# A change to a kernel

A Trainium2 kernel in raw Bass. Each change is traced through the code before it is run; then its result is given, and at the end why.

## The inputs

From the reference program:

~~~python
kernel_name = 'mk_xattn_ffn_d1_seqx_r8_934b3d'
~~~

The reference program's inputs, by name, type and shape:

~~~text
x: float32 [64, 64, 128]
ctx_1024: float32 [64, 64, 128]
L0_xattn_Wq: float32 [128, 128]
L0_xattn_bq: float32 [128]
L0_xattn_Wk: float32 [128, 128]
L0_xattn_bk: float32 [128]
L0_xattn_Wv: float32 [128, 128]
L0_xattn_bv: float32 [128]
L0_xattn_Wo: float32 [128, 128]
L0_xattn_bo: float32 [128]
L0_ffn_shared_w1: float32 [256, 128]
L0_ffn_shared_w2: float32 [128, 256]
L0_ffn_expert_w1: float32 [8, 256, 128]
L0_ffn_expert_w2: float32 [8, 128, 256]
L0_ffn_router_w: float32 [8, 128]
L0_ffn_ln_gamma: float32 [128]
L0_ffn_ln_beta: float32 [128]
~~~

## The kernel

This version passes the check below. Parts that the changes do not touch are left out, as marked.

~~~python
from contextlib import ExitStack
import concourse.bass as bass
from concourse import mybir
ALU = mybir.AluOpType
ACT = mybir.ActivationFunctionType
X = mybir.AxisListType.X
F32 = mybir.dt.float32
F16 = mybir.dt.float16
BF16 = mybir.dt.bfloat16
I32 = mybir.dt.int32
P = 128
D = 128
S = 64
HEADS, HD = 16, 8
QUADS = HEADS // 4
TILE = 128
CH = 256
NB = CH // S
EXPERTS = 8
FE = 256
BLOCKS = EXPERTS + 1
LN_EPS = 1e-5
VW = HD + 1
LNE = 4.1588830833596715
ROW = 2 * D + 4
GATE, TOKEN = 2 * D, 2 * D + 1
def block_program(nc, x_in, ctx_in, wts_in, ffn_in, out):
    TOKENS = out.shape[0]
    NCH = TOKENS // CH
    NT = TOKENS // TILE
    SLOTS = -(-((TOKENS + EXPERTS * (TILE - 1)) // TILE) // 8) * 8
    STEPS = SLOTS // 2
    ROWBUFS = 6
    assert (STEPS - 8) % ROWBUFS == 0
# ... lines 35 to 41 stand in the diff
            return stack.enter_context(nc.sbuf_tensor(name, shape, dt))
        def sem(name):
            return stack.enter_context(nc.semaphore(name))
# ... lines 45 to 56 left out
        w_abs = sb("w_abs", [P, WB, 2, FE])
# ... lines 58 to 60 left out
        ones = sb("ones", [P, P])
        thr1 = sb("thr1", [P, WB, FE])
        thr2 = sb("thr2", [P, WB, D])
        s1 = sb("s1", [P, BLOCKS * 2])
# ... lines 65 to 69 left out
        c_t = sb("c_t", [P, NCH, CH])
        x_res = sb("x_res", [P, 2, 2, D])
# ... lines 72 to 75 left out
        negmean = sb("negmean", [P, 2, 2])
        nmr = sb("nmr", [P, 2, 2])
        minus_half = sb("minus_half", [P, 2])
# ... lines 79 to 86 stand in the diff
        sel = sb("sel", [P, HEADS // 2, 2, S], BF16)
        e_t = sb("e_t", [P, 2, 2, 4, 2, S])
        rden = sb("rden", [P, HEADS])
        attn = sb("attn", [P, 2, 2, HEADS, HD])
        attnT = sb("attnT", [P, CH])
# ... lines 92 to 108 left out
        before = sb("before", [P, P], BF16)
# ... lines 110 to 148 left out
        banks = [stack.enter_context(nc.psum_tensor(f"bank{i}", [P, 512], F32)) for i in range(8)]
        A = banks[0:2]
        ST = banks[2:4]
        AV = banks[4]
        M0, M1, M2 = banks[5:8]
        XT = (banks[0], banks[7])
        F1 = ((banks[1], banks[2]), (banks[3], banks[4]))
        YY = (banks[5], banks[6])
        wts_loaded = sem("wts_loaded")
# ... lines 158 to 165 stand in the diff
        rows_free = sem("rows_free")
        out_stored = [sem("out_stored0"), sem("out_stored1")]
        consts = sem("consts")
        k_zeroed = sem("k_zeroed")
# ... lines 170 to 172 left out
        w_abs_done = sem("w_abs_done")
        w_sums_done = sem("w_sums_done")
        thr_done = sem("thr_done")
        weights_done = sem("weights_done")
# ... lines 177 to 183 left out
        q_lo_done, k_lo_done = sem("q_lo_done"), sem("k_lo_done")
        v_done = sem("v_done")
        a_done = [sem("a_done0"), sem("a_done1")]
        max_done = [sem("max_done0"), sem("max_done1")]
        negmax_turned = sem("negmax_turned")
        negmaxT_ready = sem("negmaxT_ready")
        st_done = [sem("st_done0"), sem("st_done1")]
        e_done = [sem("e_done0"), sem("e_done1")]
        av_done = sem("av_done")
        rden_done = sem("rden_done")
        attn_done = sem("attn_done")
        attn_turned = sem("attn_turned")
        attnT_ready = sem("attnT_ready")
# ... lines 197 to 205 left out
        shifted_done = sem("shifted_done")
# ... lines 207 to 209 left out
        dest_done = sem("dest_done")
# ... lines 211 to 230 left out
        g32_done = sem("g32_done")
        f2_done = sem("f2_done")
        parts_done = sem("parts_done")
# ... lines 234 to 244 stand in the diff
            return M1[64 * hp:64 * hp + 64, 0:CH].rearrange("p (x d) -> p x d", d=HD)
        def v_part(r, hp, lo=0, hi=HD):
            return v_t[64 * hp:64 * hp + 64, r].rearrange("p b pr hp d -> p hp (b pr) d")[:, hp, :, lo:hi]
        def has(j):
            return 0 <= j < NCH
        GROUPS = ((0, 1), (1, 4), (4, 8), (8, NCH))
# ... lines 251 to 262 left out
        def _(sp):
            def load_x(g):
                lo, hi = GROUPS[g]
                sp.dma_start(x_all[:, lo:hi].rearrange("p c t d -> p (c t d)"), x_in[:, lo * CH:hi * CH]).then_inc(x_loaded[g], 16)
            def load_c(g):
                lo, hi = GROUPS[g]
                sp.dma_start(c_t[:, lo:hi].rearrange("p c n -> p (c n)"), ctx_in[:, lo * CH:hi * CH]).then_inc(c_loaded[g], 16)
            def load_ffn_weights(g):
                sp.dma_start(w_in[:, 3 * g:3 * g + 3].rearrange("p e l f -> p (e l f)"),
                             ffn_in[:, 3 * g * 2 * FE:(3 * g + 3) * 2 * FE]).then_inc(ffn_w_loaded[g], 16)
            load_x(0)
            sp.dma_start(wts[:, :], wts_in).then_inc(wts_loaded, 16)
            load_c(0)
# ... lines 276 to 309 stand in the diff
                    sp.dma_start(by_expert[e * TOKENS:e * TOKENS + TILE], zeros[:, :]).then_inc(region_cleared, 16)
            def body(c, r, k):
                if k == 0:
                    load_x(3)
                    load_c(3)
# ... lines 315 to 324 stand in the diff
            sp.wait_ge(scattered[1], NCH * 16)
            def body(u, m, k):
                if k >= 2:
                    sp.wait_ge(h_turned, u - 1)
                    carry_waits(sp)
                sp.wait_ge(rows_free, u + 1)
                carry_waits(sp)
                for i in range(2):
                    row = sp.value_load(tab[0:1, 0, bass.ds(u * 2 + i, 1)], min_val=0, max_val=EXPERTS * TOKENS - TILE)
                    sp.dma_start(in_rows[:, m, i, :], by_expert[bass.ds(row, TILE), :]).then_inc(rows_loaded[m % 2], 16)
            steps(sp, body)
            for r in range(2):
                sp.wait_ge(out_stored[r], STEPS * 16)
        @block.gpsimd
        def _(pool):
# ... lines 340 to 364 left out
            for o, pat, base, cm in iotas:
                last = nc.gpsimd.iota(o, pattern=pat, base=base, channel_multiplier=cm, allow_small_or_imprecise_dtypes=True)
            last.then_inc(consts, 1)
            def x_scale(c, r, k):
                pool.wait_ge(stats_done, c + 1)
                if k >= 2:
                    pool.wait_ge(xn_ready, c - 1)
                nc.gpsimd.tensor_tensor(rstd[:, r], veps[:, r], minus_half[:, :], ALU.pow).then_inc(rstd_done, 1)
                pool.wait_ge(rstd_done, c * 2 + 1)
# ... lines 374 to 383 stand in the diff
                if k >= 1:
                    pool.wait_ge(n2_done, c * 2)
# ... lines 386 to 439 left out
        def _(pe):
            mm, tr = nc.tensor.matmul, nc.tensor.transpose
            def turn_x(c, r, k):
# ... lines 443 to 445 left out
                for i in range(2):
                    last = tr(M0[:, i * P:(i + 1) * P], xn[:, r, i, :], ident[:, :])
                last.then_inc(x_turned, 1)
            def proj_q(c, r):
                pe.wait_ge(xT_ready, c + 1)
                mm(M0[:, 0:CH], wT[:, 0, :], xT[:, r, :], start=True, stop=True).then_inc(q_proj, 1)
            def proj_k(c, k, before_it):
                pe.wait_ge(c_loaded[group_of(k)], 16)
                before_it()
                mm(M1[:, 0:CH], wT[:, 1, :], c_t[:, c], start=True, stop=True).then_inc(k_proj, 1)
            def proj_v(c, before_it):
                before_it()
                for b in range(NB):
                    src = c_t[:, c, b * S:(b + 1) * S]
                    for hp in range(2):
# ... lines 461 to 476 stand in the diff
                before_it()
# ... lines 478 to 484 stand in the diff
                for pr in range(4):
                    pair = 4 * hh + pr
                    q, m = pair // 2, (pair % 2) * 2
                    mm(ST[hh][:, pr * 128:(pr + 1) * 128], sel[:, pair].rearrange("p a b -> p (a b)"), negmaxT[:, i, :],
                       start=True, stop=False, skip_group_check=True)
# ... lines 490 to 496 stand in the diff
                for hh in range(2):
                    pe.wait_ge(e_done[hh], T + 1)
                pe.wait_ge(v_done, T // 2 * 2 + 2)
                if T >= 1:
                    pe.wait_ge(attn_done, T)
                for pair in range(HEADS // 2):
                    for b in range(2):
                        last = mm(AV[64 * b:64 * b + 64, pair * 2 * VW:(pair + 1) * 2 * VW], e_t[:, i, pair // 4, pair % 4, b, :],
                                  v_t[:, r, 2 * i + b, pair].rearrange("p a b -> p (a b)"), start=True, stop=True,
                                  skip_group_check=True)
                last.then_inc(av_done, 1)
            def turn_attn(c, r, before_it):
                pe.wait_ge(attn_done, (c + 1) * 2)
                before_it()
                carry_waits(pe)
                for i in range(2):
                    last = tr(M1[:, i * P:(i + 1) * P], attn[:, r, i].rearrange("p a b -> p (a b)"), ident[:, :])
                last.then_inc(attn_turned, 1)
            def proj_o(c, before_it):
                pe.wait_ge(attnT_ready, c + 1)
                before_it()
                for i in range(2):
                    last = mm(M0[:, i * P:(i + 1) * P], attnT[:, i * P:(i + 1) * P], woT[:, :], start=True, stop=True)
                last.then_inc(y_done, 1)
            def turn_n2(c, r, before_it):
                pe.wait_ge(n2_done, (c + 1) * 2)
                before_it()
                for i in range(2):
                    last = tr(M1[:, i * P:(i + 1) * P], rows[:, r, i, 0:D], ident[:, :])
                last.then_inc(n2_turned, 1)
            def route(c, before_it):
                pe.wait_ge(hT_ready, c + 1)
                before_it()
                for i in range(2):
                    last = mm(M2[:, i * EXPERTS:(i + 1) * EXPERTS], hT32[:, i * TILE:(i + 1) * TILE], rwT[:, :],
                              start=True, stop=True)
                last.then_inc(logits_done, 1)
            def count(c, k, before_it):
                pe.wait_ge(onehot_done, c + 1)
                if k >= 3:
                    pe.wait_ge(seen_done, c)
                before_it()
                mm(M2[:, 0:EXPERTS], before[:, :], onehot_b[:, 0, :], start=True, stop=False)
                mm(M2[:, 0:EXPERTS], ones_b[:, :], seen[:, :], start=False, stop=True)
                mm(M2[:, EXPERTS:2 * EXPERTS], before[:, :], onehot_b[:, 1, :], start=True, stop=False)
# ... lines 542 to 547 stand in the diff
                for n in range(2):
                    mm(bank[:, FE:FE + D], ones[:, :], w_abs[:, e % WB, 1, n * D:(n + 1) * D], start=(n == 0), stop=(n == 1),
                       skip_group_check=True)
                for n in range(2):
                    last = mm(bank[:, FE + D + n:FE + D + n + 1], w_abs[:, e % WB, 0, n * P:(n + 1) * P], ones[:, 0:1], start=True, stop=True,
                              skip_group_check=True)
                last.then_inc(w_sums_done, 1)
# ... lines 555 to 562 left out
            proj_k(1, 1, lambda: pe.wait_ge(k_lo_done, 1))
            mm(M2[:, 0:D], bv_col[:, 0:1].to_broadcast([P, P]), woT[:, :], start=True, stop=True).then_inc(bv_proj, 1)
            for e in range(3):
                sums(e, (ST[0], ST[1], AV)[e])
            proj_v(0, lambda: (pe.wait_ge(q_lo_done, 2), pe.wait_ge(k_lo_done, 2)))
            turn_x(2, 0, 2)
            proj_q(2, 0)
            proj_k(2, 2, lambda: pe.wait_ge(v_done, 2))
            for e in range(3, 6):
# ... lines 572 to 638 stand in the diff
            mm(M2[:, 0:EXPERTS], ones_b[:, :], seen[:, :], start=True, stop=True).then_inc(counts_done, 1)
            pe.wait_ge(attn_done, NT)
            def experts_of(u):
                return [pe.value_load(tab[0:1, 1, bass.ds(u * 2 + i, 1)], min_val=0, max_val=EXPERTS - 1) for i in range(2)]
            def turn_h(u, m, k):
                r = m % 2
                pe.wait_ge(rows_loaded[m % 2], twos(u, m % 2, 0) * 2)
                if k >= 2:
                    pe.wait_ge(h32_done, u - 1)
                for i in range(2):
                    last = tr(XT[r][:, i * TILE:(i + 1) * TILE], in_rows[:, m, i, 0:D], ident[:, :])
                last.then_inc(h_turned, 1)
            def layer1(u, r, k, experts):
# ... lines 652 to 654 left out
                for c in range(2):
                    for n, h in enumerate((h_hi, h_lo)):
                        last = mm(F1[r][0][:, c * CH:(c + 1) * CH], t1[:, 0, c, :], h[:, r, :], start=(n == 0), stop=(n == 1))
                last.then_inc(f1_done, 1)
                for i, e in enumerate(experts):
                    for c in range(2):
                        for n, h in enumerate((h_hi, h_lo)):
                            last = mm(F1[r][1][:, c * CH + i * TILE:c * CH + (i + 1) * TILE],
# ... lines 663 to 665 left out
            def layer2(u, r, k, experts):
                if k >= 2:
                    pe.wait_ge(o_done, u - 1)
                for w in range(2):
                    pe.wait_ge(g32_done, u * 2 + 1 + w)
                    for i, e in enumerate(experts):
                        o = YY[r][:, (2 * w + i) * D:(2 * w + i + 1) * D]
                        for c in range(2):
                            wt = t2[:, 0, c, :] if w == 0 else t2[:, bass.ds(e + 1, 1), c, :].rearrange("p a b -> p (a b)")
                            last = mm(o, g32[:, r, w, c, i * TILE:(i + 1) * TILE], wt, start=(c == 0), stop=(c == 1))
# ... lines 676 to 693 left out
        def _(act):
            fn = nc.scalar.activation
            def normalise(c, r, k):
# ... lines 697 to 699 left out
                for i in range(2):
                    last = fn(xn[:, r, i, :], x_all[:, c, i, :], ACT.Identity, bias=nmr[:, r, i:i + 1], scale=rstd[:, r, i:i + 1])
                last.then_inc(xn_ready, 1)
            def keep_xT(c, r, k):
                act.wait_ge(x_turned, c + 1)
                if k >= 2:
                    act.wait_ge(q_proj, c - 1)
                fn(xT[:, r, :], M0[:, 0:CH], ACT.Copy).then_inc(xT_ready, 1)
            def abs_and_sign(e):
                act.wait_ge(ffn_w_loaded[e // 3], 16)
                if e >= WB:
                    act.wait_ge(w_sums_done, e - WB + 1)
                    act.wait_ge(weights_done, e - WB + 1)
                fn(w_abs[:, e % WB].rearrange("p a b -> p (a b)"), w_in[:, e].rearrange("p a b -> p (a b)"), ACT.Abs)
                fn(w_sign[:, e % WB].rearrange("p a b -> p (a b)"), w_in[:, e].rearrange("p a b -> p (a b)"), ACT.Sign).then_inc(w_abs_done, 1)
            def q_hi(c, r, k):
                act.wait_ge(q_proj, c + 1)
# ... lines 717 to 728 stand in the diff
                if k >= 2:
                    act.wait_ge(av_done, (c - 1) * 2)
                for hp in range(2):
                    fn(v_part(r, hp), v_sums(hp), ACT.Copy).then_inc(v_done, 1)
            def keep_negmaxT(T, i, k):
                act.wait_ge(negmax_turned, T + 1)
                if k >= 1:
                    for hh in range(2):
                        act.wait_ge(st_done[hh], T - 1)
                fn(negmaxT[:, i, :], M2[:, :].bitcast(BF16)[:, 0:P], ACT.Copy).then_inc(negmaxT_ready, 1)
            def exponentials(T, i, k, hh):
                act.wait_ge(st_done[hh], T + 1)
                if k >= 2:
                    act.wait_ge(av_done, T - 1)
                fn(e_t[:, i, hh].rearrange("p a b c -> p (a b c)"), ST[hh][:, :], ACT.Exp, bias=lne_col, scale=SCALE).then_inc(e_done[hh], 1)
            def keep_attnT(c):
                act.wait_ge(attn_turned, c + 1)
                fn(attnT[:, :], M1[:, 0:CH], ACT.Copy).then_inc(attnT_ready, 1)
            def keep_hT(c):
                act.wait_ge(n2_turned, c + 1)
                fn(hT32[:, :], M1[:, 0:CH], ACT.Identity, bias=ln_col[:, 1:2], scale=ln_col[:, 0:1]).then_inc(hT_ready, 1)
# ... lines 750 to 759 left out
            for e in range(3):
                abs_and_sign(e)
            keep_v(0, 0, 0)
            normalise(2, 0, 2)
            keep_xT(2, 0, 2)
            q_hi(2, 0, 2)
            k_hi(2, 0, 2)
            for e in range(3, 6):
                abs_and_sign(e)
# ... lines 769 to 803 stand in the diff
                if k >= 2:
                    act.wait_ge(h_done, u - 1)
                fn(h32[:, r, :], XT[r][:, 0:CH], ACT.Identity, bias=ln_col[:, 1:2], scale=ln_col[:, 0:1]).then_inc(h32_done, 1)
            def silus(u, r, k, experts):
# ... lines 808 to 810 left out
                for c in range(2):
                    last = fn(g32[:, r, 0, c, :], F1[r][0][:, c * CH:(c + 1) * CH], ACT.Silu, scale=s1[:, c:c + 1])
                last.then_inc(g32_done, 1)
                act.wait_ge(f1_done, u * 2 + 2)
                for i, e in enumerate(experts):
                    for c in range(2):
                        last = fn(g32[:, r, 1, c, i * TILE:(i + 1) * TILE], F1[r][1][:, c * CH + i * TILE:c * CH + (i + 1) * TILE],
# ... lines 818 to 829 left out
        def _(dve):
# ... lines 831 to 845 left out
            def x_moments(c, r, k):
                dve.wait_ge(x_loaded[group_of(k)], 16)
                for i in range(2):
                    v.bn_stats(stats[:, i, :], x_all[:, c, i, :]).then_inc(st_chain, 1)
            def x_aggregate(c, r, k):
                if k >= 2:
                    dve.wait_ge(rstd_done, (c - 1) * 2)
                for i in range(2):
                    dve.wait_ge(st_chain, c * 4 + 1 + i)
                    carry_waits(dve)
                    v.bn_aggr(mv[:, r, i, :], stats[:, i, :]).then_inc(st_chain, 1)
            def x_eps(c, r):
                dve.wait_ge(st_chain, c * 4 + 4)
                v.tensor_scalar(negmean[:, r], mv[:, r, :, 0], -1.0, None, ALU.mult)
                v.tensor_scalar(veps[:, r], mv[:, r, :, 1], LN_EPS, None, ALU.add).then_inc(stats_done, 1)
# ... lines 861 to 864 left out
            def q_lo(c, r):
                dve.wait_ge(q_hi_done, c + 1)
                v.scalar_tensor_tensor(qk_hl[:, r, 0, 1, :], M0[:, 0:CH], b_col[:, 0:1], qk_hl[:, r, 0, 0, :],
                                       ALU.add, ALU.subtract).then_inc(q_lo_done, 1)
            def k_lo(c, r):
                dve.wait_ge(k_hi_done, c + 1)
                v.scalar_tensor_tensor(qk_hl[:, r, 1, 1, :], M1[:, 0:CH], b_col[:, 1:2], qk_hl[:, r, 1, 0, :],
                                       ALU.add, ALU.subtract).then_inc(k_lo_done, 1)
            def maxima(T, i, k, hh):
                dve.wait_ge(a_done[hh], T + 1)
                if k >= 1:
                    dve.wait_ge(negmax_turned, T - 1)
                v.tensor_reduce(negmax[:, i, 8 * hh:8 * hh + 8], A[hh][:, :].rearrange("p (a b) -> p a b", b=S),
                                X, ALU.max, negate=True).then_inc(max_done[hh], 1)
# ... lines 879 to 907 left out
            def normalise2(c, r):
                dve.wait_ge(rstd2_done, c + 1)
                for i in range(2):
                    v.tensor_scalar(rows[:, r, i, 0:D], rows[:, r, i, D:2 * D], mv2[:, i, 0:1], rstd2[:, i:i + 1],
                                    ALU.subtract, ALU.mult).then_inc(n2_done, 1)
# ... lines 913 to 934 left out
            def gate_sum(c):
                dve.wait_ge(expo_done, c + 1)
                v.tensor_reduce(expsum[:, :], expo[:], X, ALU.add).then_inc(gate_chain, 1)
            def gate(c, r):
                dve.wait_ge(gate_chain, c + 1)
                v.reciprocal(rows[:, r, :, GATE], expsum[:, :]).then_inc(row_done, 1)
            def place_pick(c):
                dve.wait_ge(pos_done, c + 1)
                v.tensor_tensor(pos8m[:], M2[:, 0:2 * EXPERTS].rearrange("p (a b) -> p a b", a=2), onehot_b[:],
                                ALU.mult).then_inc(place_chain, 1)
            def place_rows(c, r):
                dve.wait_ge(place_chain, c + 1)
                with nc.allow_low_precision(reason="whole numbers below 2 ** 24"):
                    v.tensor_reduce(dest[:, r, :], pos8m[:], X, ALU.add).then_inc(dest_done, 1)
# ... lines 949 to 959 stand in the diff
                dve.wait_ge(w_abs_done, e + 1)
                if e >= 2:
                    dve.wait_ge(weights_done, e - 1)
                over1, over2 = w_over[:, o, 0, :], w_over[:, o, 1, :].rearrange("p (c d) -> p c d", d=D)
                sign2 = w_sign[:, j, 1, :].rearrange("p (c d) -> p c d", d=D)
                rows2 = thr2[:, j, :].unsqueeze(1).to_broadcast([P, 2, D])
                v.tensor_tensor(over2, w_abs[:, j, 1, :].rearrange("p (c d) -> p c d", d=D), rows2, ALU.is_gt).then_inc(chain, 1)
                v.tensor_tensor(over1, w_abs[:, j, 0, :], thr1[:, j, :], ALU.is_gt).then_inc(chain, 1)
                dve.wait_ge(chain, n[0] + 1)
                v.scalar_tensor_tensor(w2_two[:, o], over2, 2.0, sign2, ALU.mult, ALU.mult).then_inc(chain, 1)
# ... lines 970 to 984 left out
            v.tensor_tensor(b_row[:, :], M2[:, 0:D], bo_row[:, :], ALU.add).then_inc(bo_ready, 1)
            for e in range(3):
                thresholds(e, (ST[0], ST[1], AV)[e])
            q_lo(2, 0)
            k_lo(2, 0)
            quantise(0)
            for e in range(3, 6):
                thresholds(e, (ST[0], ST[1], AV)[e - 3])
            for half in range(2):
# ... lines 994 to 1053 stand in the diff
            dve.wait_ge(counts_done, 1)
            then(v.tensor_tensor(cnt[:, :], M2[:, 0:EXPERTS], region8[:, :], ALU.subtract))
            then(v.tensor_tensor(over[:], cnt[:, :].unsqueeze(2).to_broadcast([P, EXPERTS, NT]), thr[:], ALU.is_gt))
            then(v.tensor_reduce(tiles8[:, :], over[:], X, ALU.add))
            then(v.tensor_tensor(prod8[:], tiles8[:, :].unsqueeze(1).to_broadcast([P, EXPERTS, EXPERTS]), tri8[:], ALU.mult))
            v.tensor_tensor(next8[:, 0:EXPERTS - 1], cnt[:, 1:EXPERTS], cnt[:, 0:EXPERTS - 1], ALU.subtract)
            v.tensor_scalar(next8[:, EXPERTS - 1:EXPERTS], cnt[:, EXPERTS - 1:EXPERTS], -1.0, None, ALU.mult)
# ... lines 1061 to 1087 left out
            def finish_rows(u, m, k):
# ... lines 1089 to 1093 left out
                for i in range(2):
                    v.scalar_tensor_tensor(o_part[:, i, :], YY[r][:, (2 + i) * D:(3 + i) * D], in_rows[:, m, i, GATE:GATE + 1],
                                           in_rows[:, m, i, D:2 * D], ALU.mult, ALU.add).then_inc(part_done, 1)
                v.scalar_tensor_tensor(o_idx_f[:, :], in_rows[:, m, :, TOKEN], -NOWHERE, valid[:, bass.ds(u * 2, 2)],
                                       ALU.add, ALU.mult).then_inc(o_chain, 1)
                dve.wait_ge(part_done, u * 2 + 2)
                if k >= 2:
                    dve.wait_ge(out_stored[r], twos(u, r, -2) * 2)
                v.tensor_tensor(o_rows[:, r], YY[r][:, 0:2 * D].rearrange("p (a b) -> p a b", a=2), o_part[:],
# ... lines 1103 to 1105 left out
            def body(u, m, k):
                r = m % 2
                if k + 1 < STEPS:
# ... lines 1109 to 1115 stand in the diff
            finish_rows(STEPS - 1, (STEPS - 1) % ROWBUFS, STEPS - 1)
WTS = 5 * P + 13
def kernel(**inputs):
# ... lines 1119 to 1144 left out
~~~

## The check

Each version is built for the chip and then run in the instruction-level simulator with its race detector on. The run must end, and the outputs must be finite and agree with the reference within bounds. A version can fail by a data race, a semaphore race, a deadlock, NaN or inf, wrong values, a read of memory that it has not written, or a refusal by the build. The simulator fills memory that was never written with NaN and refuses most reads of bytes that still belong to an earlier tile.

## Change 1, to the kernel above

~~~diff
--- before.py
+++ after.py
@@ -35,7 +35,8 @@
     NOWHERE = float(2 * TOKENS)
     SCALE = float(HD) ** -0.5
     WB = 6
-    qk_dram = nc.dram_tensor("qk_terms", (2, 2, 4, 4, 32, CH), F16).ap()
+    SLOTS3 = 3
+    qk_dram = nc.dram_tensor("qk_terms", (SLOTS3, 2, 4, 4, 32, CH), F16).ap()
     by_expert = nc.dram_tensor("rows_by_expert", (EXPERTS * TOKENS, ROW), F32).ap()
     with ExitStack() as stack:
         def sb(name, shape, dt=F32):
@@ -79,8 +80,8 @@
         xn = sb("xn", [P, 2, 2, D])
         xT = sb("xT", [P, 2, CH])
         qk_hl = sb("qk_hl", [P, 2, 2, 2, CH], F16)
-        q_t = sb("q_t", [P, 2, QUADS, CH], F16)
-        k_t = sb("k_t", [P, 2, QUADS, NB, 4, S], F16)
+        q_t = sb("q_t", [P, SLOTS3, QUADS, CH], F16)
+        k_t = sb("k_t", [P, SLOTS3, QUADS, NB, 4, S], F16)
         v_t = sb("v_t", [P, 2, NB, 2 * QUADS, 2, VW])
         negmax = sb("negmax", [P, 2, P], BF16)
         negmaxT = sb("negmaxT", [P, 2, P], BF16)
@@ -158,8 +159,9 @@
         ffn_w_loaded = [sem(f"ffn_w_loaded{i}") for i in range(3)]
         x_loaded = [sem(f"x_loaded{i}") for i in range(4)]
         c_loaded = [sem(f"c_loaded{i}") for i in range(4)]
-        terms_stored = [sem("terms_stored0"), sem("terms_stored1")]
-        terms_loaded = [sem("terms_loaded0"), sem("terms_loaded1")]
+        q_stored = [sem(f"q_stored{i}") for i in range(SLOTS3)]
+        k_stored = [sem(f"k_stored{i}") for i in range(SLOTS3)]
+        terms_loaded = [sem(f"terms_loaded{i}") for i in range(SLOTS3)]
         region_cleared = sem("region_cleared")
         scattered = [sem("scattered0"), sem("scattered1")]
         rows_loaded = [sem("rows_loaded0"), sem("rows_loaded1")]
@@ -234,11 +236,14 @@
         part_done = sem("part_done")
         o_done = sem("o_done")
         LATE = NCH + 2
+        LATER = {3: 6, 4: 7, 5: 8}
         def chunks(eng, body):
             for c in range(LATE):
                 body(c, c % 2, c)
         def twos(c, r, shift):
             return (c + (shift + 2 - (r + shift) % 2)) * 8
+        def uses(c):
+            return (c // SLOTS3 + 1) * 16
         def carry_waits(eng):
             eng.sem_inc(carried, 1)
         def v_sums(hp):
@@ -276,34 +281,38 @@
             load_x(1)
             load_c(1)
             load_ffn_weights(0)
-            def store_terms(c, r, used):
-                if used:
-                    sp.wait_ge(terms_loaded[r], twos(c, r, -2) * 5)
+            def store_terms(c):
+                s = c % SLOTS3
+                if c >= SLOTS3:
+                    sp.wait_ge(terms_loaded[s], uses(c - SLOTS3) * 5)
                 for qk in range(2):
                     sp.wait_ge((q_lo_done, k_lo_done)[qk], c + 1)
                     carry_waits(sp)
                     for t in range(4):
                         part = t % 2 if qk == 0 else t // 2
-                        sp.dma_start(qk_dram[r, qk, :, t], qk_hl[:, r, qk, part, :]).then_inc(terms_stored[r], 16)
-            def load_terms(c, r, used):
-                sp.wait_ge(terms_stored[r], twos(c, r, 0) * 8)
+                        sp.dma_start(qk_dram[s, qk, :, t], qk_hl[:, c % 2, qk, part, :]).then_inc((q_stored, k_stored)[qk][s], 16)
+            def load_terms(c):
+                s = c % SLOTS3
+                sp.wait_ge(q_stored[s], uses(c) * 4)
+                sp.wait_ge(k_stored[s], uses(c) * 4)
                 carry_waits(sp)
-                if used:
+                if c >= SLOTS3:
                     for hh in range(2):
-                        sp.wait_ge(st_done[hh], (c - 1) * 2)
-                sp.dma_start(q_t[:, r], qk_dram[r, 0].rearrange("m t (d q) n -> (m t d) q n", q=QUADS)).then_inc(terms_loaded[r], 16)
+                        sp.wait_ge(st_done[hh], (c - SLOTS3 + 1) * 2)
+                sp.dma_start(q_t[:, s], qk_dram[s, 0].rearrange("m t (d q) n -> (m t d) q n", q=QUADS)).then_inc(terms_loaded[s], 16)
                 for m in range(4):
-                    sp.dma_start(k_t[32 * m:32 * m + 32, r, :, :, m, :].rearrange("p q b s -> p (q b) s"),
-                                 qk_dram[r, 1, m].rearrange("t (d q) (b s) -> (t d) (q b) s", q=QUADS, s=S)).then_inc(terms_loaded[r], 16)
-            store_terms(0, 0, False)
+                    sp.dma_start(k_t[32 * m:32 * m + 32, s, :, :, m, :].rearrange("p q b s -> p (q b) s"),
+                                 qk_dram[s, 1, m].rearrange("t (d q) (b s) -> (t d) (q b) s", q=QUADS, s=S)).then_inc(terms_loaded[s], 16)
+            store_terms(0)
             sp.wait_ge(k_zeroed, 1)
-            load_terms(0, 0, False)
+            load_terms(0)
             load_ffn_weights(1)
-            store_terms(1, 1, False)
-            load_terms(1, 1, False)
+            store_terms(1)
+            sp.wait_ge(k_zeroed, 2)
+            load_terms(1)
             load_x(2)
             load_c(2)
-            store_terms(2, 0, True)
+            store_terms(2)
             sp.wait_ge(vconsts, 1)
             def clear_regions():
                 for e in range(EXPERTS):
@@ -315,10 +324,12 @@
                 if k == 1:
                     clear_regions()
                     load_ffn_weights(2)
+                if has(k + 3):
+                    store_terms(c + 3)
                 if has(k + 2):
-                    load_terms(c + 2, r, True)
-                if has(k + 3):
-                    store_terms(c + 3, 1 - r, True)
+                    if k == 0:
+                        sp.wait_ge(k_zeroed, 3)
+                    load_terms(c + 2)
             chunks(sp, body)
             sp.wait_ge(tab_done, 1)
             sp.wait_ge(scattered[0], NCH * 16)
@@ -374,10 +385,11 @@
                 nc.gpsimd.tensor_tensor(nmr[:, r], negmean[:, r], rstd[:, r], ALU.mult).then_inc(rstd_done, 1)
             for c in range(2):
                 x_scale(c, c, c)
-            nc.gpsimd.memset(k_t[:, 0], 0.0)
+            nc.gpsimd.memset(k_t[:, 0], 0.0).then_inc(k_zeroed, 1)
             nc.gpsimd.memset(k_t[:, 1], 0.0).then_inc(k_zeroed, 1)
             for c in range(2, 4):
                 x_scale(c, c % 2, c)
+            nc.gpsimd.memset(k_t[:, 2], 0.0).then_inc(k_zeroed, 1)
             pool.wait_ge(bo_ready, 1)
             def scale2(c, k):
                 pool.wait_ge(stats2_done, c + 1)
@@ -461,16 +473,16 @@
                         last = mm(M1[64 * hp:64 * hp + 64, b * 64:(b + 1) * 64], src, wT[:, 2, 64 * hp:64 * hp + 64], start=True, stop=True,
                                   skip_group_check=True)
                 last.then_inc(v_proj, 1)
-            def scores_a(T, r, i, hh, k):
-                if k is not None:
-                    pe.wait_ge(terms_loaded[r], k)
+            def scores_a(T, i, hh):
+                s = T // 2 % SLOTS3
+                pe.wait_ge(terms_loaded[s], uses(T // 2) * 5)
                 if T >= 1:
                     pe.wait_ge(max_done[hh], T)
                 for b in range(2):
                     for q in (2 * hh, 2 * hh + 1):
                         t0 = i * TILE + b * S
                         last = mm(A[hh][b * S:(b + 1) * S, (q % 2) * 256:(q % 2 + 1) * 256],
-                                  q_t[:, r, q, t0:t0 + S], k_t[:, r, q, 2 * i + b].rearrange("p m s -> p (m s)"), start=True, stop=True,
+                                  q_t[:, s, q, t0:t0 + S], k_t[:, s, q, 2 * i + b].rearrange("p m s -> p (m s)"), start=True, stop=True,
                                   skip_group_check=True)
                 last.then_inc(a_done[hh], 1)
             def turn_negmax(T, i, before_it):
@@ -478,7 +490,8 @@
                 for hh in range(2):
                     pe.wait_ge(max_done[hh], T + 1)
                 tr(M2[:, :].bitcast(BF16)[:, 0:P], negmax[:, i, :], identb[:, :]).then_inc(negmax_turned, 1)
-            def scores_st(T, r, i, hh):
+            def scores_st(T, i, hh):
+                s = T // 2 % SLOTS3
                 pe.wait_ge(negmaxT_ready, T + 1)
                 if T >= 1:
                     pe.wait_ge(e_done[hh], T)
@@ -490,7 +503,7 @@
                     for b in range(2):
                         t0 = i * TILE + b * S
                         last = mm(ST[hh][:, pr * 128 + b * S:pr * 128 + (b + 1) * S],
-                                  k_t[:, r, q, 2 * i + b, m:m + 2, :].rearrange("p m s -> p (m s)"), q_t[:, r, q, t0:t0 + S],
+                                  k_t[:, s, q, 2 * i + b, m:m + 2, :].rearrange("p m s -> p (m s)"), q_t[:, s, q, t0:t0 + S],
                                   start=False, stop=True, skip_group_check=True)
                 last.then_inc(st_done[hh], 1)
             def attend(T, r, i):
@@ -542,6 +555,17 @@
                 mm(M2[:, EXPERTS:2 * EXPERTS], ones_b[:, :], onehot_b[:, 0, :], start=False, stop=False)
                 mm(M2[:, EXPERTS:2 * EXPERTS], ones_b[:, :], seen[:, :], start=False, stop=True).then_inc(pos_done, 1)
             nothing = lambda: None
+            def late_sums(e):
+                pe.wait_ge(w_abs_done, e + 1)
+                pe.wait_ge(thr_done, e)
+                mm(M2[:, 64:64 + FE], ones[:, :], w_abs[:, e % WB, 0, :], start=True, stop=True, skip_group_check=True)
+                for n in range(2):
+                    mm(M2[:, 64 + FE:64 + FE + D], ones[:, :], w_abs[:, e % WB, 1, n * D:(n + 1) * D], start=(n == 0), stop=(n == 1),
+                       skip_group_check=True)
+                for n in range(2):
+                    last = mm(M2[:, 64 + FE + D + n:64 + FE + D + n + 1], w_abs[:, e % WB, 0, n * P:(n + 1) * P], ones[:, 0:1],
+                              start=True, stop=True, skip_group_check=True)
+                last.then_inc(w_sums_done, 1)
             def sums(e, bank):
                 pe.wait_ge(w_abs_done, e + 1)
                 mm(bank[:, 0:FE], ones[:, :], w_abs[:, e % WB, 0, :], start=True, stop=True, skip_group_check=True)
@@ -572,67 +596,64 @@
                 pe.wait_ge(thr_done, e - 2)
                 sums(e, (ST[0], ST[1], AV)[e - 3])
             pe.wait_ge(bo_ready, 1)
-            scores_a(0, 0, 0, 0, 80)
-            scores_a(0, 0, 0, 1, None)
+            scores_a(0, 0, 0)
+            scores_a(0, 0, 1)
             turn_negmax(0, 0, nothing)
             pe.wait_ge(thr_done, 6)
             def body(c, r, k):
-                if has(k):
-                    scores_a(c * 2 + 1, r, 1, 0, None)
-                if has(k + 1):
-                    proj_v(c + 1, lambda: pe.wait_ge(attnT_ready, c - 1) if has(k - 2)
-                           else pe.wait_ge(k_lo_done, c + 3))
                 if has(k - 1):
                     attend(c * 2 - 1, 1 - r, 1)
-                if has(k):
-                    scores_a(c * 2 + 1, r, 1, 1, None)
-                    scores_st(c * 2, r, 0, 1)
-                    scores_st(c * 2, r, 0, 0)
-                    turn_negmax(c * 2 + 1, 1, lambda: pe.wait_ge(dest_done, c - 2) if has(k - 3)
-                                else pe.wait_ge(negmaxT_ready, c * 2 + 1))
-                if has(k + 1):
-                    scores_a(c * 2 + 2, 1 - r, 0, 1, twos(c, r, 1) * 5)
                 if has(k + 3):
                     if k < 2:
                         pe.wait_ge(q_lo_done, c + 3)
                     turn_x(c + 3, 1 - r, k + 3)
+                if has(k + 1):
+                    proj_v(c + 1, lambda: pe.wait_ge(attnT_ready, c - 1) if has(k - 2)
+                           else pe.wait_ge(k_lo_done, c + 3))
+                if has(k):
+                    scores_a(c * 2 + 1, 1, 0)
+                if has(k + 3):
+                    proj_q(c + 3, 1 - r)
+                if has(k):
+                    scores_st(c * 2, 0, 1)
                 if has(k - 2):
                     turn_n2(c - 2, r, lambda: pe.wait_ge(v_done, (c + 2) * 2) if has(k + 1)
                             else pe.wait_ge(attnT_ready, c - 1))
+                if has(k):
+                    scores_a(c * 2 + 1, 1, 1)
+                    scores_st(c * 2, 0, 0)
                 if has(k + 3):
                     proj_k(c + 3, k + 3, lambda: pe.wait_ge(hT_ready, c - 1) if has(k - 2)
                            else pe.wait_ge(v_done, (c + 2) * 2))
-                    proj_q(c + 3, 1 - r)
-                if has(k):
-                    scores_st(c * 2 + 1, r, 1, 1)
-                if has(k + 1):
-                    scores_a(c * 2 + 2, 1 - r, 0, 0, None)
                 if has(k - 2):
-                    route(c - 2, lambda: pe.wait_ge(negmaxT_ready, c * 2 + 2) if has(k)
+                    route(c - 2, lambda: pe.wait_ge(negmaxT_ready, c * 2 + 1) if has(k)
                           else pe.wait_ge(dest_done, c - 2))
+                if has(k):
+                    attend(c * 2, r, 0)
+                    turn_negmax(c * 2 + 1, 1, lambda: pe.wait_ge(shifted_done, c - 1) if has(k - 2)
+                                else pe.wait_ge(negmaxT_ready, c * 2 + 1))
                 if has(k - 1):
                     turn_attn(c - 1, 1 - r, lambda: pe.wait_ge(k_lo_done, c + 4) if has(k + 3)
                               else pe.wait_ge(hT_ready, c - 1) if has(k - 2)
                               else pe.wait_ge(v_done, (c + 2) * 2))
-                if has(k):
-                    attend(c * 2, r, 0)
+                if has(k - 2):
+                    count(c - 2, k, lambda: pe.wait_ge(negmaxT_ready, c * 2 + 2) if has(k)
+                          else pe.wait_ge(shifted_done, c - 1))
                 if has(k + 1):
-                    turn_negmax(c * 2 + 2, 0, lambda: pe.wait_ge(shifted_done, c - 1) if has(k - 2)
-                                else pe.wait_ge(negmaxT_ready, c * 2 + 2))
+                    scores_a(c * 2 + 2, 0, 1)
+                    scores_a(c * 2 + 2, 0, 0)
+                if has(k):
+                    scores_st(c * 2 + 1, 1, 1)
                 if has(k - 1):
                     proj_o(c - 1, lambda: pe.wait_ge(q_lo_done, c + 4) if has(k + 3)
                            else pe.wait_ge(x2_done, c - 1))
                 if has(k):
-                    scores_st(c * 2 + 1, r, 1, 0)
-                if has(k - 2):
-                    count(c - 2, k, lambda: pe.wait_ge(negmaxT_ready, c * 2 + 3) if has(k + 1)
-                          else pe.wait_ge(shifted_done, c - 1))
-                if k == NCH:
-                    for hh in range(2):
-                        pe.wait_ge(max_done[hh], NT)
-                        pe.wait_ge(e_done[hh], NT)
-                    for e in range(6, 9):
-                        sums(e, (A[0], A[1], ST[0])[e - 6])
+                    scores_st(c * 2 + 1, 1, 0)
+                if has(k + 1):
+                    turn_negmax(c * 2 + 2, 0, lambda: pe.wait_ge(dest_done, c - 1) if has(k - 2)
+                                else pe.wait_ge(negmaxT_ready, c * 2 + 2))
+                if k in LATER:
+                    late_sums(LATER[k])
             chunks(pe, body)
             pe.wait_ge(seen_done, NCH)
             pe.wait_ge(dest_done, NCH)
@@ -717,12 +738,12 @@
                 if k == 0:
                     act.wait_ge(wts_loaded, 16)
                 if k >= 2:
-                    act.wait_ge(terms_stored[r], twos(c, r, -2) * 8)
+                    act.wait_ge(q_stored[(c - 2) % SLOTS3], uses(c - 2) * 4)
                 fn(qk_hl[:, r, 0, 0, :], M0[:, 0:CH], ACT.Identity, bias=b_col[:, 0:1]).then_inc(q_hi_done, 1)
             def k_hi(c, r, k):
                 act.wait_ge(k_proj, c + 1)
                 if k >= 2:
-                    act.wait_ge(terms_stored[r], twos(c, r, -2) * 8)
+                    act.wait_ge(k_stored[(c - 2) % SLOTS3], uses(c - 2) * 4)
                 fn(qk_hl[:, r, 1, 0, :], M1[:, 0:CH], ACT.Identity, bias=b_col[:, 1:2]).then_inc(k_hi_done, 1)
             def keep_v(c, r, k):
                 act.wait_ge(v_proj, c + 1)
@@ -769,35 +790,37 @@
             keep_negmaxT(0, 0, 0)
             normalise(3, 1, 3)
             def body(c, r, k):
+                if has(k + 3):
+                    keep_xT(c + 3, 1 - r, k + 3)
                 if has(k + 1):
                     keep_v(c + 1, 1 - r, k + 1)
+                if has(k + 3):
+                    q_hi(c + 3, 1 - r, k + 3)
+                if has(k - 2):
+                    keep_hT(c - 2)
                 if has(k):
                     exponentials(c * 2, 0, 2 * k, 1)
                 if has(k + 3):
-                    keep_xT(c + 3, 1 - r, k + 3)
-                if has(k):
-                    keep_negmaxT(c * 2 + 1, 1, k)
+                    k_hi(c + 3, 1 - r, k + 3)
+                if has(k):
                     exponentials(c * 2, 0, 2 * k, 0)
-                if has(k - 2):
-                    keep_hT(c - 2)
-                if has(k + 3):
-                    k_hi(c + 3, 1 - r, k + 3)
-                    q_hi(c + 3, 1 - r, k + 3)
-                if has(k - 1):
-                    keep_attnT(c - 1)
-                if has(k + 1):
-                    keep_negmaxT(c * 2 + 2, 0, k + 1)
                 if has(k - 2):
                     act.wait_ge(shifted_done, c - 1)
                     fn(expo[:], shifted[:], ACT.Exp).then_inc(expo_done, 1)
+                if has(k):
+                    keep_negmaxT(c * 2 + 1, 1, k)
+                if has(k - 1):
+                    keep_attnT(c - 1)
+                if has(k):
+                    exponentials(c * 2 + 1, 1, 2 * k + 1, 1)
                 if has(k + 4):
                     normalise(c + 4, r, k + 4)
-                if has(k):
-                    exponentials(c * 2 + 1, 1, 2 * k + 1, 1)
+                if has(k + 1):
+                    keep_negmaxT(c * 2 + 2, 0, k + 1)
+                if has(k):
                     exponentials(c * 2 + 1, 1, 2 * k + 1, 0)
-                if k == NCH - 1:
-                    for e in range(6, 9):
-                        abs_and_sign(e)
+                if k + 1 in LATER:
+                    abs_and_sign(LATER[k + 1])
             chunks(act, body)
             def keep_h(u, r, k):
                 act.wait_ge(h_turned, u + 1)
@@ -949,11 +972,16 @@
             def thresholds(e, bank):
                 j = e % WB
                 dve.wait_ge(w_sums_done, e + 1)
-                if e >= WB:
-                    dve.wait_ge(weights_done, e - WB + 1)
                 v.tensor_scalar(thr1[:, j, :], bank[:, 0:FE], 0.5 / D, 0.5e-5, ALU.mult, ALU.max)
                 v.tensor_scalar(s1[:, 2 * e:2 * e + 2], bank[:, FE + D:FE + D + 2], 1.0 / D, 1e-5, ALU.mult, ALU.max)
                 v.tensor_scalar(thr2[:, j, :], bank[:, FE:FE + D], 0.5 / FE, 0.5e-5, ALU.mult, ALU.max).then_inc(thr_done, 1)
+            def late_thresholds(e):
+                j = e % WB
+                dve.wait_ge(w_sums_done, e + 1)
+                dve.wait_ge(weights_done, e - WB + 1)
+                v.tensor_scalar(thr1[:, j, :], M2[:, 64:64 + FE], 0.5 / D, 0.5e-5, ALU.mult, ALU.max)
+                v.tensor_scalar(s1[:, 2 * e:2 * e + 2], M2[:, 64 + FE + D:64 + FE + D + 2], 1.0 / D, 1e-5, ALU.mult, ALU.max)
+                v.tensor_scalar(thr2[:, j, :], M2[:, 64 + FE:64 + FE + D], 0.5 / FE, 0.5e-5, ALU.mult, ALU.max).then_inc(thr_done, 1)
             def quantise(e):
                 j, o = e % WB, e % 2
                 dve.wait_ge(thr_done, e + 1)
@@ -994,60 +1022,57 @@
                 maxima(0, 0, 0, half)
             quantised = {0: (1, 2), 1: (3, 4), 2: (5,)}
             def body(c, r, k):
-                if has(k):
-                    maxima(c * 2 + 1, 1, k, 0)
-                    maxima(c * 2 + 1, 1, k, 1)
-                if has(k + 4):
-                    x_moments(c + 4, r, k + 4)
-                    x_aggregate(c + 4, r, k + 4)
-                    x_eps(c + 4, r)
-                if has(k - 2):
-                    normalise2(c - 2, r)
                 if has(k - 1):
                     denominators(c * 2 - 1)
                     if k - 1 >= 2:
                         dve.wait_ge(attn_turned, c - 2)
                     divide(c * 2 - 1, 1 - r, 1)
-                if has(k + 1):
-                    maxima(c * 2 + 2, 0, k + 1, 1)
+                if has(k + 4):
+                    x_moments(c + 4, r, k + 4)
+                if has(k - 2):
+                    normalise2(c - 2, r)
+                if has(k + 4):
+                    x_aggregate(c + 4, r, k + 4)
+                    x_eps(c + 4, r)
                 if has(k + 3):
-                    k_lo(c + 3, 1 - r)
-                if has(k + 1):
-                    maxima(c * 2 + 2, 0, k + 1, 0)
-                for e in quantised.get(k, ()):
-                    quantise(e)
-                if k == NCH + 1:
-                    for e in range(6, 9):
-                        thresholds(e, (A[0], A[1], ST[0])[e - 6])
-                    quantise(6)
-                    quantise(7)
+                    q_lo(c + 3, 1 - r)
+                if has(k):
+                    maxima(c * 2 + 1, 1, k, 0)
+                    maxima(c * 2 + 1, 1, k, 1)
                 if has(k - 2):
                     pick_top(c - 2)
                     pick_shift(c - 2, k - 2)
                     pick_rank(c - 2)
                 if has(k + 3):
-                    q_lo(c + 3, 1 - r)
+                    k_lo(c + 3, 1 - r)
                 if has(k - 2):
                     pick_first(c - 2)
                     pick_onehot(c - 2, k - 2)
+                    gate_sum(c - 2)
                 if has(k):
                     denominators(c * 2)
+                if has(k - 2):
+                    gate(c - 2, r)
+                if has(k):
                     if k >= 2:
                         dve.wait_ge(attn_turned, c - 1)
                     divide(c * 2, r, 0)
                 if has(k - 2):
-                    gate_sum(c - 2)
+                    place_pick(c - 2)
+                    place_rows(c - 2, r)
+                if has(k + 1):
+                    maxima(c * 2 + 2, 0, k + 1, 1)
+                    maxima(c * 2 + 2, 0, k + 1, 0)
                 if has(k - 1):
                     residual(c - 1, 1 - r, k - 1)
                     moments2(c - 1, 1 - r)
                     aggregate2(c - 1, k - 1)
-                if has(k - 2):
-                    gate(c - 2, r)
-                if has(k - 1):
                     variance2(c - 1)
-                if has(k - 2):
-                    place_pick(c - 2)
-                    place_rows(c - 2, r)
+                for e in quantised.get(k, ()):
+                    quantise(e)
+                if k in LATER:
+                    late_thresholds(LATER[k])
+                    quantise(LATER[k])
             chunks(dve, body)
             row8 = lambda a: a.unsqueeze(1).to_broadcast([P, SLOTS, EXPERTS])
             col8 = lambda a: a.unsqueeze(2).to_broadcast([P, SLOTS, EXPERTS])
@@ -1109,7 +1134,6 @@
                     split_h(u + 1, 1 - r, k + 1)
                 if k >= 1:
                     finish_rows(u - 1, (m + ROWBUFS - 1) % ROWBUFS, k - 1)
-            quantise(8)
             dve.wait_ge(tab_done, 1)
             split_h(0, 0, 0)
             steps(dve, body)
~~~

### Trace

1. The diff, in order.
   - `qk_dram`, `q_t`, `k_t`: 2 slots become 3.
   - `terms_stored` is split into `q_stored`/`k_stored`, three each. `terms_loaded` becomes three. `uses(c)` and `LATER = {3: 6, 4: 7, 5: 8}` are new.
   - SP: `store_terms`/`load_terms` use slot `c % 3`, and the body stores before it loads.
   - Pool: each `memset` of a `k_t` slot increments `k_zeroed`, with a third added.
   - PE: `scores_a`/`scores_st` use slot `T // 2 % 3`. `late_sums` writes bank `M2` columns 64 to 449. The body is reordered and the sums into A/ST at `k == NCH` are removed.
   - ACT: `q_hi`/`k_hi` wait on the split semaphores. The body is reordered, with `abs_and_sign` for experts 6 to 8 at k = 2, 3, 4.
   - DVE: `late_thresholds` reads `M2`. The body is reordered and quantisation of 6 to 8 moves to k = 3, 4, 5.

2. Space. `q_t` grows by 4·256·2 = 2048 bytes per partition and `k_t` by 4·4·4·64·2 = 8192. Many allocations are left out, so the total cannot be formed.

3. Do the counts match? `store_terms` issues four DMAs per tensor, so 64 per use, and the waits ask `uses(c) * 4`. Chunks 0, 3, 6 give 64, 128, 192. A load is 1 + 4 DMAs = 80, and the waits ask `uses(c) * 5`. They agree.

4. Can other increments meet those waits? The next store into slot s is for c+3, after `terms_loaded[s]` covers chunk c, and that load itself waited for both store counts in full. The `q_hi(c)` wait on chunk c-2 could be met early only by chunk c+1, whose store waits for `q_lo(c+1)`, itself behind `q_hi(c)`. Closed.

5. Slot reuse. `load_terms(c)` waits `st_done[hh] >= (c - 2) * 2`, which for c = 3 is 2: both tiles of chunk 0. The `scores_a` reads of that chunk precede those on PE, where matmuls complete in program order. The `qk_hl` overwrite at c waits for all four stores of chunk c-2 for that tensor. Closed.

6. Is slot 2 zeroed before its load? The third memset raises `k_zeroed` to 3, and the SP body at k = 0 waits 3 before `load_terms(2)`. Slots 0 and 1 wait 1 and 2. The Pool memset stands behind `x_scale(3)`, which needs `xn_ready >= 2`, met by the first two normalisations. Closed.

7. Does SP deadlock? At body k, `store_terms(k+3)` needs `q_lo`/`k_lo` of k+3, made in body k by `proj_q`/`proj_k`. The terms PE needs in body k for `scores_a(2k+2)` are chunk k+1, loaded in SP body k-1, whose store needed chunk k+2 from body k-1. No cycle.

8. PE against ACT and DVE at a middle trip, k = 3.
   - `attend(5)` needs exponentials from body 2.
   - `proj_v(4)` follows `attnT_ready >= 2`, so M1 has been read.
   - `turn_n2(1)` needs `normalise2(1)`, early in DVE body 3, and `v_done >= 10`.
   - `proj_k(6)` follows `keep_hT(1)`. `turn_attn(2)` follows `k_lo(6)`, and `proj_o(2)` follows `q_lo(6)`.
   - ACT's order (`keep_xT`, `keep_v`, `q_hi`, `keep_hT`, exponentials, `k_hi`) follows PE's issue order closely enough that each wait points backward.
   - DVE's `maxima(7)` precede `pick_top`, as `scores_a(7)` precede `turn_negmax(7)`. No cycle appears.

9. First and last trips. At k = 0 `proj_v(1)` waits `k_lo_done >= 3`, met before the loop. At k = NCH - 1 no `turn_negmax(2k+2)` is issued. At k = NCH `route` waits `dest_done >= NCH - 2`, the chunk counted one body earlier. These close.

10. Ordinary traffic in M2. `route` waits `negmaxT_ready >= 2k+1`. `turn_negmax(2k+1)` waits `shifted_done`. `count` waits `negmaxT_ready >= 2k+2`. `turn_negmax(2k+2)` waits `dest_done >= k-1`. Every PE write follows the visible reader of the previous contents.

11. New traffic in M2. The bf16 transpose fills 128·2 = 256 bytes, which is fp32 columns 0 to 63. `late_sums` uses columns 64 to 449, inside 512 and disjoint in bytes. Its pair with `start=(n == 0)` runs consecutively, and clearing the written-bits leaves the transposed data alone. Values are sound.

12. Are `late_sums` ordered behind M2's reader? At the end of PE body 3 come `turn_negmax(8, ...)` and then `late_sums(6)`. The latter waits only `pe.wait_ge(w_abs_done, e + 1)` = 7 and `pe.wait_ge(thr_done, e)` = 6.
    - `thr_done` reaches 6 before the DVE loop.
    - `w_abs_done` reaches 7 at the end of ACT body 2, from `if k + 1 in LATER: abs_and_sign(LATER[k + 1])`.
    - The reader is `keep_negmaxT(c * 2 + 2, 0, k + 1)` in ACT body 3: `fn(negmaxT[:, i, :], M2[:, :].bitcast(BF16)[:, 0:P], ACT.Copy)`, after `negmax_turned >= 9`.
    - Neither wait implies `negmaxT_ready >= 9`.

    So after the transpose, PE may write M2 on all partitions while ScalarE reads M2 on all partitions.

13. Do disjoint columns excuse it? By the Trainium skill's PSUM page, a TensorE write and a ScalarE read of one bank and quadrant at the same time raise `PSUM_COLLISION`, even at disjoint columns; the hardware does not arbitrate. The guard must be by bank. The same pair recurs at k = 4 (`turn_negmax(10)`, `late_sums(7)`) and k = 5 (`turn_negmax(12)`, `late_sums(8)`).

14. The other side: can PE's next M2 write meet `late_thresholds(6)`? DVE body 3 ends with it. PE's first M2 write in body 4 is `route(2)`, behind `turn_n2(2)`, which waits for `normalise2(2)` in DVE body 4. VectorE is strict FIFO, so that read is past. `late_sums(7)` also waits `thr_done >= 7`. Closed.

15. Moved quantisation. `abs_and_sign(8)` waits `weights_done >= 3`, met by `quantise(2)` in DVE body 0. `late_thresholds(8)` waits `weights_done >= 3` before overwriting `thr1[:, 2]`. Calls run 0, then 1 to 5, then 6, 7, 8, matching the cumulative counts. DVE waits `w_sums_done >= 7` at the end of body 3; PE gets there needing only `maxima(8)` and `place_rows(1)`, both earlier on DVE. Closed.

16. Weighing. Slots, counts, zeroing and the reordered queues hold where printed. The one open pair is `late_sums` against `keep_negmaxT` in bank M2, unordered on three trips and close in time, because PE starts the sums right behind the transpose. The bytes are disjoint, so a purely byte-level detector would let it pass; by bank it is a conflict. The forecast is a PSUM bank conflict.

Verdict before the run: it fails with a data race (chance of passing: 35 in 100).

### Result

The version failed with a data race.

~~~text
PsumBankConflict: PSUM bank conflict (core 0): Activation READ(bank7) and the earlier PE WRITE(bank7) both use PSUM bank 7, partitions 0-31, and nothing orders them: the earlier instruction is PE instruction #519 and engine Activation is only synchronized with PE instructions through #514.
Prior Instruction I-2317 :  PE Matmult out=[dt.float32@bank7_set+449:[[512, 128], [1, 1]]] in=[dt.float32@ones_set:[[128, 128], [1, 1]], dt.float32@w_abs_set+128:[[3072, 128], [1, 128]]] start_tensor_calc=True stop_tensor_calc=True tile_size=(128, 128) tile_position=(0, 0)  update:S[w_sums_done]++1
Current Instruction I-6120 : ACT Activation wait:S[st_done1]>=7 out=[dt.bfloat16@negmaxT_set:[[256, 128], [1, 128]]] in=[dt.bfloat16@bank7_set:[[1024, 128], [1, 128]], 0, 1, 0] func=ActivationFunctionType.Copy  update:S[negmaxT_ready]++1
~~~

## Trying a fix

Step 12 found this fault. Bank 7 is `M2`; PE #519 is the last matmul of `late_sums(6)`. The ACT Copy waits `st_done1 >= 7`, so it is `keep_negmaxT` for tile 8, ordered through PE #514 only. `late_sums` must wait for that copy.

~~~diff
--- before.py
+++ after.py
@@ -654,4 +654,5 @@
                                 else pe.wait_ge(negmaxT_ready, c * 2 + 2))
                 if k in LATER:
+                    pe.wait_ge(negmaxT_ready, c * 2 + 3)
                     late_sums(LATER[k])
             chunks(pe, body)
~~~

The copy of tile 2k+2 raises `negmaxT_ready` to 2k+3, so waits of 9, 11 and 13 put each group of sums behind its reader. Before that copy ACT needs only work that PE has already issued by then, and DVE reaches `late_thresholds` last in its body, so no cycle appears. The remaining risk is a second fault in the reordered queues or in left-out waits, hidden so far because the run stopped at trip 3. Chance of passing: 84 in 100.

The patched version passed the check.

The pass confirms that waiting for `negmaxT_ready` closes the reported conflict; the patched version was not run on a chip. The patch cures the fault and gives up the overlap of the sums with that copy.

Two statements of the forecast are false. "ACT needs only work that PE has already issued": `act.wait_ge(shifted_done, c - 1)` needs DVE work. "last in its body": `quantise(LATER[k])` follows `late_thresholds`. Neither closes a cycle.

## Why change 1 failed

The rule that decides the case is the one on the Trainium skill's PSUM page: accesses by two engines are kept apart by bank and 32-partition quadrant, so disjoint columns give no protection. The original kernel ran these sums in A and ST after `max_done` and `e_done` had reached NT, when the readers of those banks were finished.

A run on a chip would go wrong if the two accesses overlap: the page measures wrong read data as well as the error (this kernel not run there).

The trace in hindsight. The forecast was right. Step 12 decided it by naming the two waits and the unguarded reader, and step 13 supplied the bank rule.

Three statements are false. Step 14, "DVE body 3 ends with it": `quantise(6)` follows `late_thresholds(6)`; the VectorE order argued there still holds. Step 15, "needing only `maxima(8)` and `place_rows(1)`": PE also needs, for example, `q_lo_done` at 7 for `proj_o(2)` and `attn_done` at 6 for `turn_attn(2)`, both earlier on DVE, so no cycle follows.

Step 16, "The one open pair": `late_thresholds(6)` also reads M2, on VectorE, and nothing printed orders that read against `keep_negmaxT(8)` on ScalarE. The PSUM page counts two engines' reads of one bank and quadrant as a collision too. The trace did not name this second pair. The patched version orders it as well: DVE waits for `w_sums_done` at 7, which PE now raises only after the copy.

Step 10 rests partly on left-out lines, such as `pick_shift`. The result settles the space doubt of step 2, since the version was built and ran, and the byte-level doubt of step 16.

To carry over. When a change adds matmul writes to unused columns of a PSUM bank, check that they are ordered against every other engine's access to that bank in the same 32-partition quadrants, because disjoint columns do not prevent a conflict.
